# Conv layer's inner matmul loop: first eight taps split into 64-row halves, interleaved over PSUM banks, with paired-job scheduling removed

A Trainium2 kernel in Tile, reviewed for correctness before it was run.

## The reference

~~~python
import numpy as np
import jax
import jax.numpy as jnp
def _softmax(x, axis=-1):
    return jax.nn.softmax(x, axis=axis)
def _gelu(x):
    return jax.nn.gelu(x, approximate=True)
def _silu(x):
    return jax.nn.silu(x)
def _sigmoid(x):
    return jax.nn.sigmoid(x)
def _layernorm(x, axis=-1, eps=1e-5):
    m = jnp.mean(x, axis=axis, keepdims=True)
    v = jnp.var(x, axis=axis, keepdims=True)
    return (x - m) / jnp.sqrt(v + eps)
def _scatter_add(tgt, idx, src, axis=0):
    return tgt.at[idx].add(src)
def _segment_sum(src, seg, n):
    return jax.ops.segment_sum(src, seg, n)
kernel_name = 'mk_conv_preact_d4_conv_nhwc16_41741b'
def setup_inputs(seed: int = 0):
    np.random.seed(seed)
    _w = jnp.asarray
    def _rec_inputs():
        import jax
        import jax.numpy as jnp
        _gk = jax.random.key(seed)
        x = -0.006082 + 1.001 * jax.random.normal(jax.random.fold_in(_gk, 1), (4, 32, 32, 16), jnp.float32)
        return x
    x = _rec_inputs()
    def _L0_conv_setup():
        import jax, jax.numpy as jnp
        from jax import lax
        import numpy as np
        B, H, W_, C, F = (4, 32, 32, 16, 16)
        KH, KW = (3, 3)
        L = 1.0
        key = jax.random.key(seed)
        k1, k2, k3, k4 = jax.random.split(key, 4)
        inputs = jax.random.normal(k1, (B, H, W_, C), dtype=jnp.float32)
        m_scale = 1.0 / np.sqrt(H * W_ * 1)
        g_scale = 1.0 / np.sqrt(KH * KW * C)
        M = jax.random.normal(k2, (H, W_, 1, H, W_, 1), dtype=jnp.float32) * m_scale
        Wp = jax.random.normal(k3, (H, W_, 1, H, W_, 1), dtype=jnp.float32) * m_scale
        G = jax.random.normal(k4, (H, W_, KH, KW, C, F), dtype=jnp.float32) * g_scale
        return {'inputs': inputs, 'M': M, 'Wp': Wp, 'G': G}
    _L0_conv_all = _L0_conv_setup()
    _L0_conv_in = {k: v for k, v in _L0_conv_all.items() if k in ('M', 'Wp', 'G', )}
    del _L0_conv_all
    def _L1_conv_setup():
        import jax, jax.numpy as jnp
        from jax import lax
        import numpy as np
        B, H, W_, C, F = (4, 32, 32, 16, 16)
        KH, KW = (3, 3)
        L = 1.0
        key = jax.random.key(seed)
        k1, k2, k3, k4 = jax.random.split(key, 4)
        inputs = jax.random.normal(k1, (B, H, W_, C), dtype=jnp.float32)
        m_scale = 1.0 / np.sqrt(H * W_ * 1)
        g_scale = 1.0 / np.sqrt(KH * KW * C)
        M = jax.random.normal(k2, (H, W_, 1, H, W_, 1), dtype=jnp.float32) * m_scale
        Wp = jax.random.normal(k3, (H, W_, 1, H, W_, 1), dtype=jnp.float32) * m_scale
        G = jax.random.normal(k4, (H, W_, KH, KW, C, F), dtype=jnp.float32) * g_scale
        return {'inputs': inputs, 'M': M, 'Wp': Wp, 'G': G}
    _L1_conv_all = _L1_conv_setup()
    _L1_conv_in = {k: v for k, v in _L1_conv_all.items() if k in ('M', 'Wp', 'G', )}
    del _L1_conv_all
    def _L2_conv_setup():
        import jax, jax.numpy as jnp
        from jax import lax
        import numpy as np
        B, H, W_, C, F = (4, 32, 32, 16, 16)
        KH, KW = (3, 3)
        L = 1.0
        key = jax.random.key(seed)
        k1, k2, k3, k4 = jax.random.split(key, 4)
        inputs = jax.random.normal(k1, (B, H, W_, C), dtype=jnp.float32)
        m_scale = 1.0 / np.sqrt(H * W_ * 1)
        g_scale = 1.0 / np.sqrt(KH * KW * C)
        M = jax.random.normal(k2, (H, W_, 1, H, W_, 1), dtype=jnp.float32) * m_scale
        Wp = jax.random.normal(k3, (H, W_, 1, H, W_, 1), dtype=jnp.float32) * m_scale
        G = jax.random.normal(k4, (H, W_, KH, KW, C, F), dtype=jnp.float32) * g_scale
        return {'inputs': inputs, 'M': M, 'Wp': Wp, 'G': G}
    _L2_conv_all = _L2_conv_setup()
    _L2_conv_in = {k: v for k, v in _L2_conv_all.items() if k in ('M', 'Wp', 'G', )}
    del _L2_conv_all
    def _L3_conv_setup():
        import jax, jax.numpy as jnp
        import numpy as np
        ORDER = 8
        IN_DIM = 16
        OUT_DIM = 16
        B, L1, L2 = (4, 512, 512)
        key = jax.random.key(seed)
        k1, k2, k3, k4 = jax.random.split(key, 4)
        scale = 1.0 / ORDER
        x = jax.random.normal(k1, (B, L1, L2, IN_DIM), dtype=jnp.float32)
        h0 = jax.random.normal(k2, (IN_DIM, OUT_DIM, 1, 1), dtype=jnp.float32) * scale
        numerators = jax.random.normal(k3, (4, IN_DIM, OUT_DIM, ORDER, ORDER), dtype=jnp.float32) * scale
        denumerator = jax.random.normal(k4, (IN_DIM, OUT_DIM, ORDER, ORDER), dtype=jnp.float32) * scale
        return {'x': x, 'h0': h0, 'numerators': numerators, 'denumerator': denumerator}
    _L3_conv_all = _L3_conv_setup()
    _L3_conv_in = {k: v for k, v in _L3_conv_all.items() if k in ('h0', 'numerators', 'denumerator', )}
    del _L3_conv_all
    return {
        "x": x,
        "L0_conv_M": _L0_conv_in["M"],
        "L0_conv_Wp": _L0_conv_in["Wp"],
        "L0_conv_G": _L0_conv_in["G"],
        "L1_conv_M": _L1_conv_in["M"],
        "L1_conv_Wp": _L1_conv_in["Wp"],
        "L1_conv_G": _L1_conv_in["G"],
        "L2_conv_M": _L2_conv_in["M"],
        "L2_conv_Wp": _L2_conv_in["Wp"],
        "L2_conv_G": _L2_conv_in["G"],
        "L3_conv_h0": _L3_conv_in["h0"],
        "L3_conv_numerators": _L3_conv_in["numerators"],
        "L3_conv_denumerator": _L3_conv_in["denumerator"],
    }
def reference(x, L0_conv_M, L0_conv_Wp, L0_conv_G, L1_conv_M, L1_conv_Wp, L1_conv_G, L2_conv_M, L2_conv_Wp, L2_conv_G, L3_conv_h0, L3_conv_numerators, L3_conv_denumerator):
    import jax
    import jax.numpy as jnp
    def _L0_conv_ref(inputs, M, Wp, G):
        import jax, jax.numpy as jnp
        from jax import lax
        import numpy as np
        B, H, W_, C, F = (4, 32, 32, 16, 16)
        KH, KW = (3, 3)
        L = 1.0
        b, h, w, c = inputs.shape
        kh, kw, f = (G.shape[2], G.shape[3], G.shape[5])
        M2 = M[:, :, 0, :, :, 0]
        W2 = Wp[:, :, 0, :, :, 0]
        first = jnp.einsum('ijpq,bpqc->bijc', M2, inputs)
        K = jnp.transpose(G, (2, 3, 4, 0, 1, 5)).reshape(kh, kw, c, h * w * f)
        shifted = lax.conv_general_dilated(inputs, K, window_strides=(1, 1), padding='SAME', dimension_numbers=('NHWC', 'HWIO', 'NHWC'))
        shifted = shifted.reshape(b, h, w, h, w, f)
        diff = jax.nn.relu(inputs[:, :, :, None, None, :] - shifted)
        second = jnp.einsum('ijpq,bpqijc->bijc', W2, diff)
        return first - L * second
    def _L1_conv_ref(inputs, M, Wp, G):
        import jax, jax.numpy as jnp
        from jax import lax
        import numpy as np
        B, H, W_, C, F = (4, 32, 32, 16, 16)
        KH, KW = (3, 3)
        L = 1.0
        b, h, w, c = inputs.shape
        kh, kw, f = (G.shape[2], G.shape[3], G.shape[5])
        M2 = M[:, :, 0, :, :, 0]
        W2 = Wp[:, :, 0, :, :, 0]
        first = jnp.einsum('ijpq,bpqc->bijc', M2, inputs)
        K = jnp.transpose(G, (2, 3, 4, 0, 1, 5)).reshape(kh, kw, c, h * w * f)
        shifted = lax.conv_general_dilated(inputs, K, window_strides=(1, 1), padding='SAME', dimension_numbers=('NHWC', 'HWIO', 'NHWC'))
        shifted = shifted.reshape(b, h, w, h, w, f)
        diff = jax.nn.relu(inputs[:, :, :, None, None, :] - shifted)
        second = jnp.einsum('ijpq,bpqijc->bijc', W2, diff)
        return first - L * second
    def _L2_conv_ref(inputs, M, Wp, G):
        import jax, jax.numpy as jnp
        from jax import lax
        import numpy as np
        B, H, W_, C, F = (4, 32, 32, 16, 16)
        KH, KW = (3, 3)
        L = 1.0
        b, h, w, c = inputs.shape
        kh, kw, f = (G.shape[2], G.shape[3], G.shape[5])
        M2 = M[:, :, 0, :, :, 0]
        W2 = Wp[:, :, 0, :, :, 0]
        first = jnp.einsum('ijpq,bpqc->bijc', M2, inputs)
        K = jnp.transpose(G, (2, 3, 4, 0, 1, 5)).reshape(kh, kw, c, h * w * f)
        shifted = lax.conv_general_dilated(inputs, K, window_strides=(1, 1), padding='SAME', dimension_numbers=('NHWC', 'HWIO', 'NHWC'))
        shifted = shifted.reshape(b, h, w, h, w, f)
        diff = jax.nn.relu(inputs[:, :, :, None, None, :] - shifted)
        second = jnp.einsum('ijpq,bpqijc->bijc', W2, diff)
        return first - L * second
    def _L3_conv_ref(x, h0, numerators, denumerator):
        import jax, jax.numpy as jnp
        import numpy as np
        ORDER = 8
        IN_DIM = 16
        OUT_DIM = 16
        B, L1, L2 = (4, 512, 512)
        l1, l2 = (x.shape[-3], x.shape[-2])
        a = jnp.pad(denumerator, ((0, 0), (0, 0), (1, 0), (1, 0)), constant_values=1.0)
        b = jnp.pad(numerators, ((0, 0), (0, 0), (0, 0), (1, 0), (1, 0)), constant_values=0.0)
        H_truncated = jnp.fft.rfft2(b, s=(l1, l2)) / jnp.fft.rfft2(a, s=(l1, l2))
        h_truncated = jnp.fft.irfft2(H_truncated, s=(l1, l2))
        H = jnp.fft.rfft2(h_truncated, s=(2 * l1, 2 * l2))
        H_cc = H[0]
        H_full = h0 + H_cc
        X = jnp.fft.rfft2(x, s=(2 * l1, 2 * l2), axes=(-3, -2))
        Y = jnp.einsum('...hwi,ijhw->...hwj', X, H_full)
        y = jnp.fft.irfft2(Y, s=(2 * l1, 2 * l2), axes=(-3, -2))
        return y[..., :l1, :l2, :]
    def _gn(v, G=8, eps=1e-5):
        B_, H_, W_, C_ = v.shape
        g = v.reshape(B_, H_, W_, G, C_ // G)
        m = jnp.mean(g, axis=(1, 2, 4), keepdims=True)
        s = jnp.var(g, axis=(1, 2, 4), keepdims=True)
        return ((g - m) / jnp.sqrt(s + eps)).reshape(v.shape)
    def _ln_c(v, eps=1e-6):
        m = jnp.mean(v, axis=-1, keepdims=True)
        s = jnp.var(v, axis=-1, keepdims=True)
        return (v - m) / jnp.sqrt(s + eps)
    def _ln_t(v, eps=1e-5):
        m = jnp.mean(v, axis=-1, keepdims=True)
        s = jnp.var(v, axis=-1, keepdims=True)
        return (v - m) / jnp.sqrt(s + eps)
    def _to_tokens(v):
        B_, H_, W_, C_ = v.shape
        return v.reshape(B_, H_ * W_, C_)
    def _from_tokens(t, like):
        return t.reshape(like.shape)
    x = x + _L0_conv_ref(_gn(x), L0_conv_M, L0_conv_Wp, L0_conv_G)
    x = x + _L1_conv_ref(_gn(x), L1_conv_M, L1_conv_Wp, L1_conv_G)
    x = x + _L2_conv_ref(_gn(x), L2_conv_M, L2_conv_Wp, L2_conv_G)
    x = x + _L3_conv_ref(_gn(x), L3_conv_h0, L3_conv_numerators, L3_conv_denumerator)
    return x
~~~

## The kernel before

This version passed the check below.

~~~python
from contextlib import ExitStack
import concourse.bass as bass
import concourse.tile as tile
from concourse import mybir
from concourse._compat import with_exitstack
F32 = mybir.dt.float32
F32R = mybir.dt.float32r
AF = mybir.ActivationFunctionType
ALU = mybir.AluOpType
AX = mybir.AxisListType
PSUM = bass.MemoryType.PSUM
DRAM = bass.MemoryType.DRAM
P = 128
B, C, S = 4, 16, 32
NBLK = 128
ROW = B * 34
SPAN = 31 * ROW + 3 * 34 + 32
GC = 8
NF = S * (S // 2 + 1)
FCH = [(f, min(P, NF - f)) for f in range(0, NF, P)]
PITCH = 40
HLEN = 8 + S * PITCH
TQ = 4
@with_exitstack
def conv_stack_kernel(ctx, tc, x, M, W, G, den, num, h0, cst, dft, idft, out):
    nc = tc.nc
    const = ctx.enter_context(tc.tile_pool(name="const", bufs=1))
    xp = ctx.enter_context(tc.tile_pool(name="xp", bufs=2))
    work = ctx.enter_context(tc.tile_pool(name="work", bufs=1))
    small = ctx.enter_context(tc.tile_pool(name="small", bufs=2))
    pp = ctx.enter_context(tc.tile_pool(name="patch", bufs=1))
    wp = ctx.enter_context(tc.tile_pool(name="wp", bufs=4))
    gp = ctx.enter_context(tc.tile_pool(name="gp", bufs=1))
    gs = ctx.enter_context(tc.tile_pool(name="gs", bufs=2))
    mp = ctx.enter_context(tc.tile_pool(name="mp", bufs=3))
    junkp = ctx.enter_context(tc.tile_pool(name="junk", bufs=1))
    dram = ctx.enter_context(tc.tile_pool(name="dram", bufs=1, space=DRAM))
    ps = ctx.enter_context(tc.tile_pool(name="ps", bufs=4, space=PSUM))
    def pair_psum():
        return ps.tile([P, 2, 512], F32, tag="pt", name="pt")
    def small_psum():
        return pair_psum()[:, 0, :]
    xs = xp.tile([P, B, NBLK], F32, tag="x", name="x")
    nc.sync.dma_start(out=xs, in_=x)
    cs = const.tile([P, 2, P], F32, name="cs")
    nc.scalar.dma_start(out=cs, in_=cst)
    ident, avg = cs[:, 0, :], cs[:, 1, :]
    ypad = const.tile([P, 3, 4, B, 34], F32, name="ypad")
    nc.gpsimd.memset(ypad, 0.0)
    zrow = const.tile([C, 3 * ROW], F32, name="zrow")
    nc.gpsimd.memset(zrow, 0.0)
    img = dram.tile([C, 3, 34, ROW], F32, name="img")
    for r in (0, 33):
        nc.scalar.dma_start(out=img[:, :, r, :], in_=zrow.rearrange("c (h x) -> c h x", h=3))
    hd = dram.tile([C, C, HLEN], F32, name="hd")
    def group_norm(xt):
        s = small.tile([P, B], F32, tag="s", name="s")
        nc.vector.tensor_reduce(s, xt, AX.X, ALU.add)
        pm = small_psum()
        nc.tensor.matmul(pm[:, :B], lhsT=avg, rhs=s, start=True, stop=True)
        mean = small.tile([P, B], F32, tag="mean", name="mean")
        nc.vector.tensor_copy(mean, pm[:, :B])
        xc = work.tile([P, B, NBLK], F32, tag="xc", name="xc")
        nc.vector.tensor_tensor(
            xc, xt, mean.unsqueeze(2).to_broadcast([P, B, NBLK]), ALU.subtract
        )
        sq = work.tile([P, B, NBLK], F32, tag="sq", name="sq")
        nc.vector.tensor_tensor(sq, xc, xc, ALU.mult)
        ss = small.tile([P, B], F32, tag="ss", name="ss")
        nc.vector.tensor_reduce(ss, sq, AX.X, ALU.add)
        pv = small_psum()
        nc.tensor.matmul(pv[:, :B], lhsT=avg, rhs=ss, start=True, stop=True)
        v = small.tile([P, B], F32, tag="v", name="v")
        nc.vector.tensor_scalar(v, pv[:, :B], 1e-5, None, ALU.add)
        r = small.tile([P, B], F32, tag="r", name="r")
        nc.scalar.activation(r, v, AF.Sqrt)
        ri = small.tile([P, B], F32, tag="ri", name="ri")
        nc.vector.reciprocal(ri, r)
        nc.vector.tensor_tensor(ri, ri, v, ALU.mult)
        nc.vector.tensor_tensor(r, r, ri, ALU.add)
        nc.vector.tensor_scalar(r, r, 0.5, None, ALU.mult)
        rstd = small.tile([P, B], F32, tag="rstd", name="rstd")
        nc.vector.reciprocal(rstd, r)
        y = work.tile([P, B, NBLK], F32, tag="y", name="y")
        nc.vector.tensor_tensor(
            y, xc, rstd.unsqueeze(2).to_broadcast([P, B, NBLK]), ALU.mult
        )
        return y
    def load_patches(y):
        yv = y.rearrange("p b (cc q) -> p cc b q", q=S)
        whole, hi, lo = (ypad[:, k, :, :, 1:33] for k in range(3))
        nc.vector.tensor_copy(whole, yv)
        nc.vector.tensor_copy(hi.bitcast(F32R), yv)
        nc.vector.tensor_tensor(lo, yv, hi, ALU.subtract)
        rows = img[:, :, 1:33, :].rearrange("c h (cc p) x -> p c h cc x", p=8)
        for p in range(8):
            (nc.sync, nc.scalar)[p % 2].dma_start(
                out=rows[p],
                in_=ypad[p * C : (p + 1) * C].rearrange("c h cc b x -> c h cc (b x)"),
            )
        flat = img.rearrange("c h r x -> c h (r x)")
        main = pp.tile([P, 34, B, 34], F32, tag="main", name="main")
        last = pp.tile([P, 34, B, 34], F32R, tag="last", name="last")
        jobs = [(main, 0, t * C, (t // 3) * ROW + t % 3) for t in range(8)]
        jobs += [(last.bitcast(F32), 1 + k % 2, k * C, 2 * ROW + 2) for k in range(8)]
        for n, (to, h, at, shift) in enumerate(jobs):
            (nc.sync, nc.scalar)[n % 2].dma_start(
                out=to[at : at + C].rearrange("c r b x -> c (r b x)")[:, :SPAN],
                in_=flat[:, h, shift : shift + SPAN],
            )
        return main, last
    def load_m(layer, part):
        mt = mp.tile([P, 8, P], F32, tag="mt", name="mt")
        nc.gpsimd.dma_start(out=mt, in_=M[layer][:, part])
        return mt
    def first_term(layer, xt, y):
        py = small_psum()
        for b in range(B):
            nc.tensor.transpose(py[:, bass.ts(b, P)], y[:, b, :], ident)
        yt = work.tile([P, 8, B, C], F32, tag="yt", name="yt")
        nc.vector.tensor_copy(yt, py.rearrange("k (b p c) -> k p b c", b=B, p=8))
        pf = small_psum()
        for pn in range(8):
            mt = load_m(layer, pn)
            for pm in range(8):
                nc.tensor.matmul(
                    pf[:, bass.ts(pn, B * C)],
                    lhsT=mt[:, pm, :],
                    rhs=yt[:, pm].rearrange("k b c -> k (b c)"),
                    start=(pm == 0),
                    stop=(pm == 7),
                )
        ft = work.tile([P, B, 8, C], F32, tag="ft", name="ft")
        nc.vector.tensor_copy(ft, pf.rearrange("k (p b c) -> k b p c", p=8, b=B))
        pb = small_psum()
        for b in range(B):
            nc.tensor.transpose(
                pb[:, bass.ts(b, P)], ft[:, b].rearrange("k p c -> k (p c)"), ident
            )
        xf = work.tile([P, B, NBLK], F32, tag="xf", name="xf")
        nc.vector.tensor_tensor(
            xf, xt, pb.rearrange("p (b n) -> p b n", b=B), ALU.add
        )
        return xf
    def load_g(layer, ch):
        g = gs.tile([P, GC, P], F32, tag="g", name="g")
        g9 = gp.tile([P, GC, P], F32, tag="g9", name="g9")
        cols = bass.ts(ch, GC * P)
        nc.scalar.dma_start(out=g.rearrange("r n m -> r (n m)"), in_=G[layer][:P, cols])
        for t in range(8):
            nc.scalar.dma_start(
                out=g9[t * C : (t + 1) * C].rearrange("r n m -> r (n m)"),
                in_=G[layer][P : P + C, cols],
            )
        mid = g[64 : 64 + C].rearrange("r n (p f) -> r (n p) f", f=C)
        nc.gpsimd.tensor_tensor(
            mid,
            mid,
            ident[64 : 64 + C, 64 : 64 + C].unsqueeze(1).to_broadcast([C, GC * 8, C]),
            ALU.subtract,
        )
        gn = gs.tile([P, GC, P], F32R, tag="gn", name="gn")
        nc.scalar.copy(gn, g9)
        for r in (32, 96):
            lo = gn[r : r + 32]
            nc.vector.tensor_tensor(lo, g9[r : r + 32], lo.bitcast(F32), ALU.subtract)
        return g, gn
    gt = {}
    def next_g(layer, ch):
        layer, ch = layer + ch // (NBLK // GC), ch % (NBLK // GC)
        if layer < 3 and (layer, ch) not in gt:
            gt[layer, ch] = load_g(layer, ch)
    def load_w(layer, blk):
        cc, q = divmod(blk, S)
        wt = wp.tile([P, 2, S * S], F32, tag="w", name="w")
        src = W[layer][cc, :, q : q + 2, :].rearrange("p k m -> p (k m)")
        nc.sync.dma_start(
            out=wt.rearrange("p k m -> p (k m)"),
            in_=src.unsqueeze(1).to_broadcast([8, C, 2 * S * S]),
        )
        return wt
    def conv_layer(layer, xt, side=()):
        y = group_norm(xt)
        main, last = load_patches(y)
        xf = first_term(layer, xt, y)
        for _ in side:
            pass
        acc = work.tile([P, B, NBLK], F32, tag="acc", name="acc")
        jobs = [(blk, a) for blk in range(NBLK) for a in range(2)]
        wt = {}
        def main_taps(job, tiles, start):
            blk, a = job
            for t in range(4):
                nc.tensor.matmul(
                    tiles[t // 2][:, t % 2, :],
                    lhsT=gt[layer, blk // GC][0][:, blk % GC, :],
                    rhs=main[:, bass.ts(t % 2, 16), 2 * a + t // 2, :S],
                    start=start,
                    stop=not start,
                )
        def last_tap(job, tiles, start):
            blk, a = job
            for t in range(4):
                rows = slice(64 * (t % 2), 64 * (t % 2) + 64)
                nc.tensor.matmul(
                    tiles[t // 2][:, t % 2, :],
                    lhsT=gt[layer, blk // GC][1][rows, blk % GC, :],
                    rhs=last[rows, bass.ts(t % 2, 16), 2 * a + t // 2, :S],
                    start=start,
                    stop=not start,
                )
        def second_term(job, tiles):
            blk, a = job
            for t in range(2):
                junk = junkp.tile([P, S * S], F32, tag="junk", name="junk")
                nc.vector.scalar_tensor_tensor(
                    junk,
                    tiles[t].rearrange("p h m -> p (h m)"),
                    0.0,
                    wt[blk // 2][:, blk % 2, :],
                    ALU.min,
                    ALU.mult,
                    accum_out=acc[:, 2 * a + t, blk : blk + 1],
                )
        for one, two in zip(jobs[::2], jobs[1::2]):
            for blk, _ in (one, two):
                if blk % GC == 2:
                    next_g(layer, blk // GC + 1)
                if blk // 2 not in wt:
                    wt[blk // 2] = load_w(layer, blk // 2 * 2)
            p1 = [pair_psum() for _ in range(2)]
            main_taps(one, p1, True)
            p2 = [pair_psum() for _ in range(2)]
            last_tap(one, p1, False)
            last_tap(two, p2, True)
            main_taps(two, p2, False)
            second_term(one, p1)
            second_term(two, p2)
        xn = xp.tile([P, B, NBLK], F32, tag="x", name="x")
        nc.vector.tensor_tensor(xn, xf, acc, ALU.add)
        return xn
    def impulse_response():
        with tc.tile_pool(name="fs", bufs=1) as fs, tc.tile_pool(name="ft", bufs=1) as ft:
            table = fs.tile([65, 2, NF], F32, name="table")
            nc.sync.dma_start(out=table, in_=dft)
            a = fs.tile([65, 2 * P], F32, name="a")
            nc.sync.dma_start(out=a[:64], in_=den)
            nc.gpsimd.memset(a[64:65], 1.0)
            bn = fs.tile([64, 2 * P], F32, name="bn")
            nc.sync.dma_start(out=bn, in_=num)
            h0s = fs.tile([P, 2], F32, name="h0s")
            nc.sync.dma_start(out=h0s, in_=h0)
            hs = fs.tile([P, 2, HLEN], F32, name="hs")
            nc.gpsimd.memset(hs, 0.0)
            H = fs.tile([P, len(FCH), 2, 2 * P], F32, name="H")
            yield
            for ch, (f0, nf) in enumerate(FCH):
                pa, pb = small_psum(), small_psum()
                for ri in range(2):
                    cols = bass.ts(ri, 2 * P)
                    lhs = table[:, ri, f0 : f0 + nf]
                    nc.tensor.matmul(pa[:nf, cols], lhsT=lhs, rhs=a, start=True, stop=True)
                    nc.tensor.matmul(
                        pb[:nf, cols], lhsT=lhs[:64], rhs=bn, start=True, stop=True
                    )
                sa = ft.tile([P, 2, 2 * P], F32, tag="sa", name="sa")
                sb = ft.tile([P, 2, 2 * P], F32, tag="sb", name="sb")
                nc.scalar.copy(sa[:nf], pa[:nf].rearrange("p (r n) -> p r n", r=2))
                nc.scalar.copy(sb[:nf], pb[:nf].rearrange("p (r n) -> p r n", r=2))
                yield
                ar, ai, br, bi = sa[:nf, 0], sa[:nf, 1], sb[:nf, 0], sb[:nf, 1]
                hr, hi = H[:nf, ch, 0], H[:nf, ch, 1]
                d = ft.tile([P, 2 * P], F32, tag="d", name="d")[:nf]
                t = ft.tile([P, 2 * P], F32, tag="t", name="t")[:nf]
                mul = lambda o, u, w: nc.gpsimd.tensor_tensor(o, u, w, ALU.mult)
                mul(d, ar, ar)
                mul(t, ai, ai)
                nc.gpsimd.tensor_tensor(d, d, t, ALU.add)
                nc.vector.reciprocal(d, d)
                mul(hr, br, ar)
                mul(t, bi, ai)
                nc.gpsimd.tensor_tensor(hr, hr, t, ALU.add)
                mul(hr, hr, d)
                mul(hi, bi, ar)
                mul(t, br, ai)
                nc.gpsimd.tensor_tensor(hi, hi, t, ALU.subtract)
                mul(hi, hi, d)
                yield
            for half in range(2):
                ph = [small_psum(), small_psum()]
                for ch, (f0, nf) in enumerate(FCH):
                    for ri in range(2):
                        tb = ft.tile([P, 512], F32, tag="tb", name="tb", bufs=4)
                        nc.sync.dma_start(
                            out=tb[:nf], in_=idft[ri, f0 : f0 + nf, bass.ts(half, 512)]
                        )
                        for ij in range(2):
                            nc.tensor.matmul(
                                ph[ij],
                                lhsT=H[:nf, ch, ri, bass.ts(ij, P)],
                                rhs=tb[:nf],
                                start=(ch == 0 and ri == 0),
                                stop=(ch == len(FCH) - 1 and ri == 1),
                            )
                    yield
                for ij in range(2):
                    to = hs[:, ij, 8:].rearrange("p (q r) -> p q r", r=PITCH)
                    nc.scalar.copy(
                        to[:, bass.ts(half, 16), :S],
                        ph[ij].rearrange("p (q r) -> p q r", r=S),
                    )
                yield
            at = hs[:, :, 8]
            nc.vector.tensor_tensor(at, at, h0s, ALU.add)
            hv = hd.rearrange("(h j) i t -> h (j i) t", h=2)
            for ij in range(2):
                nc.sync.dma_start(out=hv[ij], in_=hs[:, ij, :])
            yield
    def load_toeplitz(k):
        t = tp.tile([P, C, TQ * PITCH], F32, tag="t", name="t")
        hv = hd.rearrange("j i t -> i j t")
        for p in range(8):
            at = 8 + k * TQ * PITCH - p
            (nc.sync, nc.scalar)[p % 2].dma_start(
                out=t[p * C : (p + 1) * C], in_=hv[:, :, at : at + TQ * PITCH]
            )
        return t
    next_g(0, 0)
    xs = conv_layer(0, xs, impulse_response())
    xs = conv_layer(1, xs)
    xs = conv_layer(2, xs)
    y3 = const.tile([P, 4, 31 + S, B], F32, name="y3")
    nc.gpsimd.memset(y3, 0.0)
    y = group_norm(xs)
    nc.vector.tensor_copy(
        y3[:, :, 31:, :], y.rearrange("p b (cc q) -> p cc q b", q=S)
    )
    xr = work.tile([P, 4, S, B], F32, tag="sq", name="xr")
    nc.scalar.copy(xr, xs.rearrange("p b (cc q) -> p cc q b", q=S))
    px = small_psum()
    for cc in range(4):
        nc.tensor.transpose(
            px[:, bass.ts(cc, P)], xr[:, cc].rearrange("p q b -> p (q b)"), ident
        )
    xo = work.tile([P, S, C], F32, tag="xo", name="xo")
    nc.scalar.copy(xo, px.rearrange("n (r j) -> n r j", j=C))
    tp = ctx.enter_context(tc.tile_pool(name="tp", bufs=3))
    po = small_psum()
    pov = po.rearrange("n (j r) -> n j r", j=C)
    for k in range(S // TQ):
        t = load_toeplitz(k)
        for q in range(TQ):
            dq = k * TQ + q
            for cc in range(4):
                nc.tensor.matmul(
                    pov[:, :, 8 * cc :],
                    lhsT=y3[:, cc, 31 - dq : 31 - dq + S, :].rearrange("p q b -> p (q b)"),
                    rhs=t[:, :, q * PITCH : q * PITCH + S - 8 * cc],
                    start=(dq == 0 and cc == 0),
                    stop=(dq == S - 1 and cc == 3),
                )
    nc.vector.tensor_tensor(xo, xo, pov.rearrange("n j r -> n r j"), ALU.add)
    nc.sync.dma_start(out=out, in_=xo)
def _tables():
    import numpy as np
    at = np.arange(P)
    same = (at[:, None] % C) // 2 == (at[None, :] % C) // 2
    cst = np.stack([np.eye(P), same / (16.0 * NBLK)], 1).astype(np.float32)
    kx, ky = (v.ravel() for v in np.meshgrid(np.arange(S // 2 + 1), np.arange(S), indexing="ij"))
    def phase(u, v):
        return 2 * np.pi * ((ky[None] * u[:, None] + kx[None] * v[:, None]) % S) / S
    u, v = (w.ravel() for w in np.meshgrid(np.arange(9), np.arange(9), indexing="ij"))
    inner = (u > 0) & (v > 0)
    ph = phase(u, v)
    dft = np.empty((65, 2, NF))
    for r, f in enumerate((np.cos(ph), -np.sin(ph))):
        dft[:64, r] = f[inner]
        dft[64, r] = f[~inner].sum(0)
    q, p = (w.ravel() for w in np.meshgrid(np.arange(S), np.arange(S), indexing="ij"))
    ph = phase(p, q).T
    w = (np.where((kx == 0) | (kx == S // 2), 1.0, 2.0) / (S * S))[:, None]
    idft = np.stack([w * np.cos(ph), -w * np.sin(ph)])
    return cst, dft.astype(np.float32), idft.astype(np.float32)
def kernel(**inputs):
    import numpy as np
    import concourse.bacc as bacc
    from concourse.bass_utils import run_bass_kernel_spmd
    cst, dft, idft = _tables()
    arrays = {
        "x": np.asarray(inputs["x"]).reshape(B, 4, 8, S, C).transpose(2, 4, 0, 1, 3).reshape(P, B, NBLK)
    }
    for i in range(3):
        m = np.asarray(inputs[f"L{i}_conv_M"]).reshape(4, 8, S, 4, 8, S)
        g = np.asarray(inputs[f"L{i}_conv_G"]).reshape(4, 8, S, 9, C, C)
        arrays[f"M{i}"] = m.transpose(3, 5, 1, 4, 0, 2).reshape(P, 8, 8, P)
        arrays[f"W{i}"] = np.asarray(inputs[f"L{i}_conv_Wp"]).reshape(4, 8, S, S * S)
        arrays[f"G{i}"] = g.transpose(3, 4, 0, 2, 1, 5).reshape(9 * C, NBLK * P)
    d = np.asarray(inputs["L3_conv_denumerator"]).transpose(2, 3, 1, 0)
    n = np.asarray(inputs["L3_conv_numerators"])[0].transpose(2, 3, 1, 0)
    arrays["den"], arrays["num"] = d.reshape(64, 2 * P), n.reshape(64, 2 * P)
    h0 = np.asarray(inputs["L3_conv_h0"]).reshape(C, C).T
    arrays["h0"] = h0.reshape(2, P).T
    arrays.update(cst=cst, dft=dft, idft=idft)
    nc = bacc.Bacc("TRN2", target_bir_lowering=False, num_devices=1)
    arrays = {f"in_{k}_dram": np.ascontiguousarray(v) for k, v in arrays.items()}
    t = {
        k: nc.dram_tensor(k, v.shape, mybir.dt.from_np(v.dtype), kind="ExternalInput").ap()
        for k, v in arrays.items()
    }
    t = {k[3:-5]: v for k, v in t.items()}
    out = nc.dram_tensor("out_0_dram", (P, S, C), F32, kind="ExternalOutput").ap()
    with tile.TileContext(nc) as tc:
        conv_stack_kernel(
            tc, t["x"], *([t[f"{k}{i}"] for i in range(3)] for k in "MWG"),
            t["den"], t["num"], t["h0"], t["cst"], t["dft"], t["idft"], out,
        )
    r = run_bass_kernel_spmd(nc, [arrays], core_ids=[0])
    got = r.results[0]["out_0_dram"].reshape(S, B, S, C)
    return np.ascontiguousarray(got.transpose(1, 2, 0, 3))
~~~

## The change

The change keeps TensorE in one tiling shape through the convolution loop. The eight fp32 taps, formerly one 128-row matmul per output bank, become two 64-row matmuls on the two row halves, ordered so that neighbouring matmuls use different halves and different banks. The ninth tap was already 64 rows deep and follows in the same shape. The pairing of jobs that shared mode switches is therefore dropped, and each `(blk, a)` computes its four banks and reduces them directly.

~~~diff
--- before.py
+++ after.py
@@ -185,58 +185,39 @@
         xf = first_term(layer, xt, y)
         for _ in side:
             pass
         acc = work.tile([P, B, NBLK], F32, tag="acc", name="acc")
-        jobs = [(blk, a) for blk in range(NBLK) for a in range(2)]
-        wt = {}
-        def main_taps(job, tiles, start):
-            blk, a = job
-            for t in range(4):
-                nc.tensor.matmul(
-                    tiles[t // 2][:, t % 2, :],
-                    lhsT=gt[layer, blk // GC][0][:, blk % GC, :],
-                    rhs=main[:, bass.ts(t % 2, 16), 2 * a + t // 2, :S],
-                    start=start,
-                    stop=not start,
-                )
-        def last_tap(job, tiles, start):
-            blk, a = job
-            for t in range(4):
-                rows = slice(64 * (t % 2), 64 * (t % 2) + 64)
-                nc.tensor.matmul(
-                    tiles[t // 2][:, t % 2, :],
-                    lhsT=gt[layer, blk // GC][1][rows, blk % GC, :],
-                    rhs=last[rows, bass.ts(t % 2, 16), 2 * a + t // 2, :S],
-                    start=start,
-                    stop=not start,
-                )
-        def second_term(job, tiles):
-            blk, a = job
-            for t in range(2):
-                junk = junkp.tile([P, S * S], F32, tag="junk", name="junk")
-                nc.vector.scalar_tensor_tensor(
-                    junk,
-                    tiles[t].rearrange("p h m -> p (h m)"),
-                    0.0,
-                    wt[blk // 2][:, blk % 2, :],
-                    ALU.min,
-                    ALU.mult,
-                    accum_out=acc[:, 2 * a + t, blk : blk + 1],
-                )
-        for one, two in zip(jobs[::2], jobs[1::2]):
-            for blk, _ in (one, two):
-                if blk % GC == 2:
-                    next_g(layer, blk // GC + 1)
-                if blk // 2 not in wt:
-                    wt[blk // 2] = load_w(layer, blk // 2 * 2)
-            p1 = [pair_psum() for _ in range(2)]
-            main_taps(one, p1, True)
-            p2 = [pair_psum() for _ in range(2)]
-            last_tap(one, p1, False)
-            last_tap(two, p2, True)
-            main_taps(two, p2, False)
-            second_term(one, p1)
-            second_term(two, p2)
+        halves = [(0, 0), (1, 1), (0, 2), (1, 3), (0, 1), (1, 0), (0, 3), (1, 2)]
+        ninth = [(0, 0), (1, 1), (0, 2), (1, 3)]
+        for blk in range(NBLK):
+            if blk % GC == 2:
+                next_g(layer, blk // GC + 1)
+            if blk % 2 == 0:
+                wt = load_w(layer, blk)
+            g, gn = (w[:, blk % GC, :] for w in gt[layer, blk // GC])
+            for a in range(2):
+                pt = [pair_psum() for _ in range(2)]
+                for n, (r, t) in enumerate(halves + ninth):
+                    rows = slice(64 * r, 64 * r + 64)
+                    w, im = (g, main) if n < 8 else (gn, last)
+                    nc.tensor.matmul(
+                        pt[t // 2][:, t % 2, :],
+                        lhsT=w[rows],
+                        rhs=im[rows, bass.ts(t % 2, 16), 2 * a + t // 2, :S],
+                        start=n < 4,
+                        stop=n >= 8,
+                    )
+                for t in range(2):
+                    junk = junkp.tile([P, S * S], F32, tag="junk", name="junk")
+                    nc.vector.scalar_tensor_tensor(
+                        junk,
+                        pt[t].rearrange("p h m -> p (h m)"),
+                        0.0,
+                        wt[:, blk % 2, :],
+                        ALU.min,
+                        ALU.mult,
+                        accum_out=acc[:, 2 * a + t, blk : blk + 1],
+                    )
         xn = xp.tile([P, B, NBLK], F32, tag="x", name="x")
         nc.vector.tensor_tensor(xn, xf, acc, ALU.add)
         return xn
     def impulse_response():
~~~

## The check

The check is the build for the chip, then a run in the instruction-level simulator with its race detector on. The run must end, and the outputs must be finite and agree with the reference within bounds. The ways it can end:

A. it passes
B. a data race: two accesses to the same memory (SBUF, PSUM or DRAM) that nothing orders, a PSUM bank conflict among them
C. a semaphore race: a wait that different increments can meet, or an increment or clear that is not ordered with a wait and can change what the wait sees
D. deadlock or hang: instructions wait on each other for ever, whether the build finds the cycle, the simulator stops, or the run times out
E. NaN or inf turns up in an output or on the way
F. wrong values: finite, but they differ from the reference by more than the check allows
G. a read of memory that was never written or still holds another tile's data, or an access out of bounds
H. the build refuses the kernel: no space, an operand or instruction that the hardware rules do not allow, or a check of the builder such as low-precision accumulation
I. the chip stops the program with an error

## The review, before the run

**PSUM accumulation across row halves (greatest risk).** Each `(blk, a)` issues 12 matmuls into four banks, t = 0..3, where t selects `pt[t // 2][:, t % 2, :]`.
- n = 0..3 cover t = 0,1,2,3 with `start=n < 4`, so each bank is opened once.
- n = 4..7 cover t = 1,0,3,2 with neither flag.
- n = 8..11 cover t = 0,1,2,3 with `stop=n >= 8`.

Bank 0 receives halves 0 and 1 (n = 0, 5), bank 1 receives 1 and 0 (n = 1, 4), bank 2 receives 0 and 1 (n = 2, 7), and bank 3 receives 1 and 0 (n = 3, 6). Every bank gets all 128 rows once, plus one ninth tap from the half used before. No `start` falls in a bank with an open group.

**Concurrent row tiles in one bank.** The Trainium skill's PSUM page says that TensorE writes from different row tiles into one bank at the same time collide. Laid out in slots, half 0 writes banks 0,2,1,3,0,2 while half 1 writes banks 1,3,0,2,1,3. No slot has both halves in one bank.

With half 1 lagging slightly, its slot k meets half 0's slot k+1: 1/2, 3/1, 0/3, 2/0, 1/2. These are all distinct. The closest cross-half reuse of one bank is three instructions apart (n = 1→4, 3→6, 5→8, 7→10). The skill's TensorE page states that matmuls start and end in program order. Since n = 4 needs n = 2's half of the array, n = 1 is done first.

**Reordering by the scheduler.** If `pt[1]` had no slot while `pt[0]` did, n = 4 and n = 5 could be placed directly after n = 1. Half 0 would then reach bank 1 just as half 1 leaves it. This needs VectorE to be the bottleneck.
- Reading 1024 fp32 from PSUM costs about (120 + 1024)/0.96 ≈ 1.2 µs, or 2.4 µs per job.
- TensorE has four slots of multi-pass fp32 matmuls with 512 columns. At an assumed four passes that is about 3.4 µs, plus the ninth tap.
- `ps` has 4 slots of two banks and a job uses two, so a slot is wanted again only two jobs later.

PE should bind, so the slots should be free in time.

**PSUM reads.** `scalar_tensor_tensor` reads `pt[t]` after the tile's stop matmuls. Tile orders this cross-engine dependency, and the slot's next first write waits for its release.

**Shared SBUF slots.** `next_g` still runs at `blk % GC == 2` for the next chunk, and `gs` still has two slots per tag. `wt = load_w(layer, blk)` runs on even blk with four slots. It is indexed `wt[:, blk % 2, :]`, equivalent to the old `wt[blk // 2]`. The load order is unchanged, so no new slot cycle appears. `junk` is still used in order by VectorE alone.

**Shapes and operands.** `w[:, blk % GC, :]` then `w[rows]` gives [64, 128]. `im[rows, bass.ts(t % 2, 16), 2 * a + t // 2, :S]` gives [64, 16, 32], which is 512 columns or one bank. Both operands start at the same partition, 0 or 64. The old `last_tap` used the same partition split in F32R, and fp32 with K = 64 at partition 0 already ran in `impulse_response`. Only fp32 starting at partition 64 is new, and the row-tile rules allow that start.

**Uninitialised reads.** `main` rows 0..127 are loaded by eight 16-row DMAs up to `SPAN`. The furthest read is 31·136 + 3·34 + 32, exactly `SPAN`. `g`, `gn` and `last` are untouched by the change.

**Numerics.** Splitting K changes only the fp32 summation order. The hi/lo F32R ninth tap uses the same rows for the same t as before.

**Semaphores.** The kernel writes none by hand.

**Least trusted place:** the `halves` order, where two row tiles accumulate into one bank with only PE order between them. A detector that treats row tiles as unordered would object.

Chances: A 73%, B 13%, C 1%, D 2%, E 1%, F 4%, G 1%, H 4%, I 1%.
Forecast: A.

## The result

The version failed with a data race.

~~~text
PsumBankConflict: PSUM bank conflict (core 0): PE WRITE(pt_505) and the earlier PE WRITE(pt_505) both use PSUM bank 5, partitions 0-31, and nothing orders them: the earlier instruction is PE instruction #136 and engine PE is only synchronized with PE instructions through #126. PSUM collision: two Tensor Engine matmuls from different row tiles (stationary operands at SBUF partitions 64 and 0, tiling mode 64x128) write the same PSUM bank quadrant (partitions 0-127 and 0-127) without ordering. The PE array runs different row tiles of one tiling mode concurrently; on trn2 this is NRT error 1004 (PSUM_COLLISION) at 4 or more fp32 columns per matmul and silently wrong sums at 1-2 columns. Order the two with a semaphore wait, or put them on different banks. (neuron-cc's scheduler fences such pairs, in a pass concourse does not run; Tile serializes the accesses to each PSUM bank.)
Prior Instruction I-508 :  PE Matmult out=[dt.float32@pt_505_set+512:[[1024, 128], [1, 512]]] in=[dt.float32@main_156_set+298112:[[4624, 64], [136, 16], [1, 32]], dt.float32@g_102_set+65536:[[1024, 64], [1, 128]]] start_tensor_calc=True stop_tensor_calc=False tile_size=(64, 128) tile_position=(64, 0) 
Current Instruction I-511 :  PE Matmult out=[dt.float32@pt_505_set+512:[[1024, 128], [1, 512]]] in=[dt.float32@main_156_set+2176:[[4624, 64], [136, 16], [1, 32]], dt.float32@g_102_set:[[1024, 64], [1, 128]]] start_tensor_calc=False stop_tensor_calc=False tile_size=(64, 128) tile_position=(0, 0) 
~~~

## The repair

A later version passed the same check. Against the failing version:

~~~diff
--- before.py
+++ after.py
@@ -14,7 +14,7 @@
 B, C, S = 4, 16, 32
 NBLK = 128
 ROW = B * 34
-SPAN = 31 * ROW + 3 * 34 + 32
+SPAN = 15 * ROW + 3 * 34 + 32
 GC = 8
 NF = S * (S // 2 + 1)
 FCH = [(f, min(P, NF - f)) for f in range(0, NF, P)]
@@ -42,9 +42,9 @@
         return pair_psum()[:, 0, :]
     xs = xp.tile([P, B, NBLK], F32, tag="x", name="x")
     nc.sync.dma_start(out=xs, in_=x)
-    cs = const.tile([P, 2, P], F32, name="cs")
+    cs = const.tile([P, 2 * P + C], F32, name="cs")
     nc.scalar.dma_start(out=cs, in_=cst)
-    ident, avg = cs[:, 0, :], cs[:, 1, :]
+    ident, avg, mid = cs[:, :P], cs[:, P : 2 * P], cs[:, 2 * P :]
     ypad = const.tile([P, 3, 4, B, 34], F32, name="ypad")
     nc.gpsimd.memset(ypad, 0.0)
     zrow = const.tile([C, 3 * ROW], F32, name="zrow")
@@ -99,16 +99,21 @@
                 in_=ypad[p * C : (p + 1) * C].rearrange("c h cc b x -> c h cc (b x)"),
             )
         flat = img.rearrange("c h r x -> c h (r x)")
-        main = pp.tile([P, 34, B, 34], F32, tag="main", name="main")
-        last = pp.tile([P, 34, B, 34], F32R, tag="last", name="last")
-        jobs = [(main, 0, t * C, (t // 3) * ROW + t % 3) for t in range(8)]
-        jobs += [(last.bitcast(F32), 1 + k % 2, k * C, 2 * ROW + 2) for k in range(8)]
-        for n, (to, h, at, shift) in enumerate(jobs):
-            (nc.sync, nc.scalar)[n % 2].dma_start(
-                out=to[at : at + C].rearrange("c r b x -> c (r b x)")[:, :SPAN],
-                in_=flat[:, h, shift : shift + SPAN],
-            )
-        return main, last
+        ims = [
+            pp.tile([P, 16, B, 34], d, tag=f"im{k}", name=f"im{k}")
+            for k, d in enumerate((F32, F32, F32R))
+        ]
+        jobs = [(t // 4, 0, t % 4, t) for t in range(8)] + [(2, 1 + k % 2, k, 8) for k in range(4)]
+        n = 0
+        for half in range(2):
+            for im, h, at, tap in jobs:
+                at, shift = 64 * half + C * at, (16 * half + tap // 3) * ROW + tap % 3
+                (nc.sync, nc.scalar)[n % 2].dma_start(
+                    out=ims[im][at : at + C].bitcast(F32).rearrange("c r b x -> c (r b x)")[:, :SPAN],
+                    in_=flat[:, h, shift : shift + SPAN],
+                )
+                n += 1
+        return ims
     def load_m(layer, part):
         mt = mp.tile([P, 8, P], F32, tag="mt", name="mt")
         nc.gpsimd.dma_start(out=mt, in_=M[layer][:, part])
@@ -143,28 +148,28 @@
         )
         return xf
     def load_g(layer, ch):
-        g = gs.tile([P, GC, P], F32, tag="g", name="g")
+        ga = gs.tile([P, GC, P], F32, tag="ga", name="ga")
+        gb = gs.tile([P, GC, P], F32, tag="gb", name="gb")
         g9 = gp.tile([P, GC, P], F32, tag="g9", name="g9")
-        cols = bass.ts(ch, GC * P)
-        nc.scalar.dma_start(out=g.rearrange("r n m -> r (n m)"), in_=G[layer][:P, cols])
-        for t in range(8):
+        src = G[layer][:, bass.ts(ch, GC * P)]
+        for half in range(2):
+            rows = slice(64 * half, 64 * half + 64)
+            nc.scalar.dma_start(out=ga[rows].rearrange("r n m -> r (n m)"), in_=src[:64])
+            nc.scalar.dma_start(out=gb[rows].rearrange("r n m -> r (n m)"), in_=src[64:P])
+        for k in range(8):
             nc.scalar.dma_start(
-                out=g9[t * C : (t + 1) * C].rearrange("r n m -> r (n m)"),
-                in_=G[layer][P : P + C, cols],
+                out=g9[k * C : (k + 1) * C].rearrange("r n m -> r (n m)"), in_=src[P : P + C]
             )
-        mid = g[64 : 64 + C].rearrange("r n (p f) -> r (n p) f", f=C)
+        gv = gb.rearrange("r n (p f) -> r (n p) f", f=C)
         nc.gpsimd.tensor_tensor(
-            mid,
-            mid,
-            ident[64 : 64 + C, 64 : 64 + C].unsqueeze(1).to_broadcast([C, GC * 8, C]),
-            ALU.subtract,
+            gv, gv, mid.unsqueeze(1).to_broadcast([P, GC * 8, C]), ALU.subtract
         )
         gn = gs.tile([P, GC, P], F32R, tag="gn", name="gn")
         nc.scalar.copy(gn, g9)
         for r in (32, 96):
             lo = gn[r : r + 32]
             nc.vector.tensor_tensor(lo, g9[r : r + 32], lo.bitcast(F32), ALU.subtract)
-        return g, gn
+        return ga, gb, gn
     gt = {}
     def next_g(layer, ch):
         layer, ch = layer + ch // (NBLK // GC), ch % (NBLK // GC)
@@ -181,42 +186,38 @@
         return wt
     def conv_layer(layer, xt, side=()):
         y = group_norm(xt)
-        main, last = load_patches(y)
+        ims = load_patches(y)
         xf = first_term(layer, xt, y)
         for _ in side:
             pass
         acc = work.tile([P, B, NBLK], F32, tag="acc", name="acc")
-        halves = [(0, 0), (1, 1), (0, 2), (1, 3), (0, 1), (1, 0), (0, 3), (1, 2)]
-        ninth = [(0, 0), (1, 1), (0, 2), (1, 3)]
         for blk in range(NBLK):
             if blk % GC == 2:
                 next_g(layer, blk // GC + 1)
             if blk % 2 == 0:
                 wt = load_w(layer, blk)
-            g, gn = (w[:, blk % GC, :] for w in gt[layer, blk // GC])
-            for a in range(2):
-                pt = [pair_psum() for _ in range(2)]
-                for n, (r, t) in enumerate(halves + ninth):
-                    rows = slice(64 * r, 64 * r + 64)
-                    w, im = (g, main) if n < 8 else (gn, last)
-                    nc.tensor.matmul(
-                        pt[t // 2][:, t % 2, :],
-                        lhsT=w[rows],
-                        rhs=im[rows, bass.ts(t % 2, 16), 2 * a + t // 2, :S],
-                        start=n < 4,
-                        stop=n >= 8,
-                    )
-                for t in range(2):
-                    junk = junkp.tile([P, S * S], F32, tag="junk", name="junk")
-                    nc.vector.scalar_tensor_tensor(
-                        junk,
-                        pt[t].rearrange("p h m -> p (h m)"),
-                        0.0,
-                        wt[:, blk % 2, :],
-                        ALU.min,
-                        ALU.mult,
-                        accum_out=acc[:, 2 * a + t, blk : blk + 1],
-                    )
+            for b in range(B):
+                pt = pair_psum()
+                for k, (w, im) in enumerate(zip(gt[layer, blk // GC], ims)):
+                    for half in range(2):
+                        rows = slice(64 * half, 64 * half + 64)
+                        nc.tensor.matmul(
+                            pt[:, half, :],
+                            lhsT=w[rows, blk % GC, :],
+                            rhs=im[rows, :, b, :S],
+                            start=k == 0,
+                            stop=k == 2,
+                        )
+                junk = junkp.tile([P, S * S], F32, tag="junk", name="junk")
+                nc.vector.scalar_tensor_tensor(
+                    junk,
+                    pt.rearrange("p h m -> p (h m)"),
+                    0.0,
+                    wt[:, blk % 2, :],
+                    ALU.min,
+                    ALU.mult,
+                    accum_out=acc[:, b, blk : blk + 1],
+                )
         xn = xp.tile([P, B, NBLK], F32, tag="x", name="x")
         nc.vector.tensor_tensor(xn, xf, acc, ALU.add)
         return xn
@@ -346,7 +347,8 @@
     import numpy as np
     at = np.arange(P)
     same = (at[:, None] % C) // 2 == (at[None, :] % C) // 2
-    cst = np.stack([np.eye(P), same / (16.0 * NBLK)], 1).astype(np.float32)
+    mid = (at % 64 < C)[:, None] * np.eye(C)[at % C]
+    cst = np.concatenate([np.eye(P), same / (16.0 * NBLK), mid], 1).astype(np.float32)
     kx, ky = (v.ravel() for v in np.meshgrid(np.arange(S // 2 + 1), np.arange(S), indexing="ij"))
     def phase(u, v):
         return 2 * np.pi * ((ky[None] * u[:, None] + kx[None] * v[:, None]) % S) / S
~~~

## Which parts matter

Each of these was run through the same check:

- only the part of the repair at lines 17 to 17 (from `SPAN = 31 * ROW + 3 * 34 + 32`) of the failing version: read memory that it had not written, or went out of bounds ("RuntimeError: Attempt to read data for sbuf tensor main_156 (id: 23) accessed memory that's uninitialized")
- only the part of the repair at lines 45 to 111 (from `cs = const.tile([P, 2, P], F32, name="cs")`) of the failing version: was refused by the build ("AssertionError: in_.size() = 32768, out.size() = 34816 in_.shape = (128, 2, 128), out.shape = (128, 272) /   line 399, in kernel: conv_stack_kernel( /   line 46, in conv_stack_kernel: nc.scalar.dma_start(out=cs, in_=cst)")
- the repair without its part at lines 17 to 17 (from `SPAN = 31 * ROW + 3 * 34 + 32`) of the failing version: was refused by the build ("IndexError: slice (None, Some(4350), None) for dimension 1 is out of range [0, 2176] for [16, 2176] /   line 396, in kernel: conv_stack_kernel( /   line 311, in conv_stack_kernel: xs = conv_layer(0, xs, impulse_response())")
- the repair without its part at lines 45 to 111 (from `cs = const.tile([P, 2, P], F32, name="cs")`) of the failing version: was refused by the build ("AssertionError: in_.size() = 34816, out.size() = 32768 in_.shape = (128, 272), out.shape = (128, 2, 128) /   line 391, in kernel: conv_stack_kernel( /   line 46, in conv_stack_kernel: nc.scalar.dma_start(out=cs, in_=cst)")
- the repair without its part at lines 189 to 190 (from `halves = [(0, 0), (1, 1), (0, 2), (1, 3), (0, 1), (1, 0), (0, 3), (1, `) of the failing version: passed the check

## Why

**The fault.** In the failing version, the row half is no longer fixed by the output bank. `halves = [(0, 0), (1, 1), (0, 2), (1, 3), (0, 1), (1, 0), (0, 3), (1, 2)]` sends each of the four banks one matmul from partitions 0-63 and one from partitions 64-127. Both have stationary operands of 64 rows, so they are two row tiles of one mode, 64x128. They accumulate into the same bank with nothing but other PE matmuls between them.

**The two instructions.** I-508 writes `pt_505_set+512`, the second bank of the pair, so t % 2 = 1. A partition of `main` holds 34·4·34 = 4624 elements. Its moving offset is 298112 = 64·4624 + 2176, and 2176 = 16·136, so it reads partition 64, image row 16, batch 0. That is entry (1, 1), n = 1, with a = 0 and `start_tensor_calc=True`. I-511 has offset 2176, so it reads partition 0 at the same image position. That is entry (0, 1), n = 4, the first matmul that returns to any bank.

Before the loop, layer 0 issues 2 PE instructions in `group_norm`, 72 in `first_term` and 20 + 40 in `impulse_response`, which makes 134. If the tool counts from one in code order, #136 is n = 1 of blk 0, a = 0. PE is synchronized only through #126, so no wait covers it.

The same pattern occurs eight times per `(blk, a)`: n = 4..7 against n = 1, 0, 3, 2, and then the `ninth` entries n = 8..11 against n = 5, 4, 7, 6.

The earlier version, which passed, did not have this pattern: `last_tap` took `rows = slice(64 * (t % 2), 64 * (t % 2) + 64)`. A given bank then saw one row half only, and its other taps used all 128 rows.

**The repair.** The new inner loop pairs `out` `pt[:, half, :]` with `rows = slice(64 * half, 64 * half + 64)` for all three k. Bank and row tile are tied together again, so the unordered pair no longer exists. This is a cure and not a silenced check: no exemption is added, and in this loop each bank is written by one row tile.

The pairing is only correct if each half holds all nine taps. The other edits provide that:
- `ims` keeps taps 0-3, taps 4-7 and the ninth tap (hi/lo) on each half, for 16 output rows per half.
- `SPAN` shrinks from 31·ROW to 15·ROW, plus the same tail, to match.
- `ga` and `gb` load the weights twice.
- `mid` in `cst` subtracts the identity on both halves.

**What the runs settle.** These edits depend on one another. `SPAN` alone reads uninitialized memory in `main`, because its upper image rows are not loaded. The repair with the old `SPAN` asks for 4350 columns of 2176 and is refused. Lines 45 to 111 alone, or the repair without them, fail on 272 columns against 256 in `cs`. Leaving the `halves` and `ninth` lists defined but unused passes, so deleting them has no effect. The message names two matmuls alone; the loads of `wt`, the `next_g` trip and the reduction into `acc` do not appear in it.

No run isolates the loop body from the layout. Keeping the failing layout and putting a semaphore wait between the two row halves, as the message suggests, is not run.

## On a chip

The Trainium skill's "PSUM — Partial Sum Buffer" page says the hardware does not keep row tiles off one bank, and that two row tiles of one tiling mode writing one bank and quadrant were measured to raise error 1004, or silently wrong sums at 1-2 columns. The matmuls here have 512 columns, so overlapping writes would raise the error. Whether n = 1 and n = 4, three instructions apart, would really overlap on a chip is not shown.

## The review in hindsight

The review named the cause and chose another letter. It worked out that each bank receives both halves, cited the rule on row tiles, and closed with "A detector that treats row tiles as unordered would object." It then gave B 13% and forecast A.

The step that the check did not accept is "Since n = 4 needs n = 2's half of the array, n = 1 is done first." It took PE program order and the occupancy of the array for an ordering, where the check asks for a wait; whether the step holds on a chip is not shown. The slot table of half 0 against half 1 is a timing argument: it finds no collision at the pace it assumes, and does not exclude one at another pace. The PSUM page it relied on leaves synchronization between row tiles to software.

The code would have shown the gap. Between n = 1 and n = 4 there are only `nc.tensor.matmul` calls on other banks, and no wait among them depends on n = 1: a slot wait of `pt[1]` would be for the users of an earlier tile. The removed `last_tap` was a second clue, because its `64 * (t % 2)` made the row half a function of the bank, and the new list drops that property.

The bank opening, the shapes, the `SPAN` bound and the slot counts were checked correctly.

## What to carry to other kernels

When a contraction is split into row tiles, list for every PSUM bank which row tiles write it. If two of one tiling mode write the same quadrant of it, this check does not count PE program order or spacing by other matmuls as ordering: look for a wait between the two, or for a layout that gives each bank one row tile. In a change that removes a mapping such as row half = bank parity, ask what that mapping protected.
